# A change to a kernel

A Trainium2 kernel in Tile. Each change is traced through the code before it is run; then its result is given, and at the end why.

## The inputs

From the reference program:

~~~python
kernel_name = 'mk_gnn_resnorm_d1_gnn_r16_4ca5b6'
~~~

The reference program's inputs, by name, type and shape:

~~~text
x: float32 [3125, 768]
src: int32 [53125]
dst: int32 [53125]
edge_type_3: int32 [53125]
L0_gnn_W1: float32 [3, 768, 768]
L0_gnn_q1: float32 [768, 4]
L0_gnn_k1: float32 [768, 4]
L0_gnn_b1: float32 [768]
L0_gnn_W2: float32 [3, 768, 768]
L0_gnn_q2: float32 [768, 1]
L0_gnn_k2: float32 [768, 1]
L0_gnn_b2: float32 [768]
~~~

## The kernel

This version passes the check below. Parts that the changes do not touch are left out, as marked.

~~~python
from bisect import bisect_right
from contextlib import ExitStack
import concourse.bass as bass
import concourse.tile as tile
from concourse import mybir
from concourse._compat import with_exitstack
from concourse.masks import make_identity
F32 = mybir.dt.float32
F32R = mybir.dt.float32r
F16 = mybir.dt.float16
BF = mybir.dt.bfloat16
I32 = mybir.dt.int32
AF = mybir.ActivationFunctionType
ALU = mybir.AluOpType
AX = mybir.AxisListType
ENG = mybir.EngineType
PSUM = bass.MemoryType.PSUM
DRAM = bass.MemoryType.DRAM
P = 128
NEG_SLOPE = 0.2
EPS = 1e-16
# ... lines 22 to 27 stand in the diff
        self.engine, self.cycles, self.done = engine, 0, []
    def add(self, i, to, moving):
        n = 1
        for k in to.shape[1:]:
            n *= k
        if moving.dtype == F32:
            n *= 4
            if to.shape[0] <= 32:
                n //= 4
        self.cycles += max(n, 64)
        self.done.append((self.cycles, i.ins.name))
        return i
    def matmul(self, to, weights, moving, **more):
        return self.add(self.engine.matmul(to, weights, moving, **more), to, moving)
    def transpose(self, to, a, unit):
        return self.add(self.engine.transpose(to, a, unit), to, a)
    def before(self, cycles):
        i = bisect_right(self.done, (cycles, "~"))
        return self.done[i - 1][1] if i else None
def _index(ap):
    return bass.IndirectOffsetOnAxis(ap=ap, axis=0)
SL = 17
CAP = SL * P
SLF = 14
FRONT = 256
BACK = CAP + P + 256
WINDOW = ((0,), (0,), (0,), (0, 1), (0, 1), (1,), (1,), (1,), (1, 2), (1, 2), (2,), (2,), (2, 3), (2, 3), (3,), (3,),
          (3,))
NARROW = ((0,), (0, 1), (0, 1), (1, 2), (1, 2), (2,), (2, 3), (3,), (3, 4), (3, 4), (4, 5), (4, 5), (5, 6), (5, 6),
          (6, 7), (6, 7), (7,))
WHOLE = 2
CUT = 8
STEPS2 = {"first": (8.4, 9, 9.05, 11.3, 11.35, 17.4),
          "second": (16.35, 17.5, 17.55, 19.8, 19.85, 25.9),
          "f": (-4, 5),
          "marks": 3,
          "h": (26.1, 26.15, 34.6, 34.7, 38.7, 38.8, 38.85),
          "d": ((43.2, 45.2, 20), (45.5, 47, 16), (51.7, 53.7, 20), (54, 55.5, 16)),
          "copy": 0.1,
          "tail": 1,
          "move": 3.3,
          "warm": (9, 6),
          "w2": 17.05}
STEPS3 = {"f": -13,
          "marks": -5,
          "q": (-19, -17.27, -3.5, -2),
          "s": (1.9, 2.2, 2.35, 2.4, 5.6, 5.7, 9.5),
          "round": 0.9,
# ... lines 76 to 92 left out
):
    nc = tc.nc
    N, D = x.shape
    R = layers[0]["W"].shape[0]
    E = src.shape[0]
# ... lines 98 to 102 left out
    H1 = l1["H"]
    F1 = D // H1
    EP = 125
    ET = E // EP
    assert EP * ET == E and D % P == 0 and H1 == 4 and l2["H"] == 1 and R == 3
# ... lines 108 to 113 left out
    LL = FRONT + E + BACK
    NK = (NB - 1) * SL + SLF
    V, S, G, T = nc.vector, nc.scalar, nc.gpsimd, Counted(nc.tensor)
    OOB = float(1 << 20)
    dram = ctx.enter_context(tc.tile_pool(name="fdram", bufs=1, space=DRAM))
    keep = ctx.enter_context(tc.tile_pool(name="keep", bufs=1))
    first_rows = {0: 0, 1: 1, 2: 2}
    ed_d = dram.tile([4, LL], F32, name="ed_d")
# ... lines 122 to 128 left out
    ident = keep.tile([P, P], F32, name="fident")
    make_identity(nc, ident)
    row = keep.tile([P, P], F32, name="frow")
    G.iota(row, pattern=[[1, P]], base=0, channel_multiplier=0, allow_small_or_imprecise_dtypes=True)
# ... lines 133 to 167 left out
    class Buffers:
        def __init__(self, more):
            w = [("W", i) for i in range(R * DT)]
            self.waiting = w[:DT] + [("x", b) for b in range(2)]
            for m in range(DT // 2, R * DT // 2):
                self.waiting += w[2 * m:2 * m + 2] + [("T", 2 * m), ("T", 2 * m + 1)]
# ... lines 174 to 176 left out
            self.at = {}
            self.go()
        def __getitem__(self, key):
            return self.rows[self.at[key]]
        def free(self, *key):
            self.spare.append(self.at.pop(key))
            self.go()
        def go(self):
            while self.waiting and (self.spare or self.waiting[0][0] == "x"):
# ... lines 186 to 196 left out
                self.at[key] = self.spare.pop(0)
# ... lines 198 to 211 left out
    def prepare(work, pools, wide, half):
        def tile_(dt):
            return work.tile([EP, ET], dt, name="e", bufs=6)
        di, si, ti = tile_(I32), tile_(I32), tile_(I32)
        for t, a in ((di, dst), (si, src), (ti, etype)):
            nc.scalar.dma_start(t, a.rearrange("(p t) -> p t", p=EP))
        cnt = work.tile([EP, 2], F32, name="cnt")
        pad = work.tile([4, FRONT], F32, name="pad")
        padb = work.tile([1, FRONT], BF, name="padb")
        front = work.tile([4, FRONT], F32, name="front")
        V.memset(pad, -BIG)
        V.memset(pad[0:3], 8192.0 * BIG)
        V.memset(front, -BIG)
        V.memset(padb, 0.0)
        ones = work.tile([EP, 1], F32, name="ones")
        V.memset(ones, 1.0)
        yield
        def store(to, t):
            G.dma_start(to[FRONT:FRONT + E].rearrange("(p t) -> p t", p=EP), t)
        dB = tile_(F32)
        V.tensor_scalar(dB, di, BIG, None, op0=ALU.mult)
        store(ed_d[1], dB)
        G.dma_start(ed_d[:, :FRONT], front)
        n = BACK // FRONT
        G.dma_start(ed_d[:, FRONT + E:].rearrange("r (c k) -> r c k", c=n),
                    pad[:, None, :].to_broadcast([4, n, FRONT]))
        G.dma_start(dr_d[:, :FRONT], padb)
        G.dma_start(dr_d[:, FRONT + E:].rearrange("r (c k) -> r c k", c=n),
                    padb[:, None, :].to_broadcast([1, n, FRONT]))
        yield
        yield
        rx = tile_(F32)
        V.scalar_tensor_tensor(rx, si, float(R), ti, op0=ALU.mult, op1=ALU.add)
        store(ed_d[0], rx)
        yield
        win = wide[:EP, :ET + P]
        c = ed_d[1:2, FRONT:FRONT + 1]
        G.dma_start(win, bass.AP(tensor=c.tensor, offset=c.offset, ap=[[ET, EP], [1, ET + P]]))
        yield
        tf = tile_(F32)
        V.tensor_copy(tf, ti)
        store(ed_d[2], tf)
        yield
        yield
        dr = half[:EP, :ET]
        V.tensor_single_scalar(di, di, P - 1, op=ALU.bitwise_and)
        V.tensor_copy(dr, di)
        store(dr_d[0], dr)
        yield
        yield
        yield
        junk = tile_(F32)
        V.tensor_tensor(junk, dB, win[:, 1:ET + 1], op=ALU.is_gt)
# ... lines 265 to 271 stand in the diff
        df = tile_(F32)
        V.tensor_sub(df, dB, win[:, 1:ET + 1])
        store(ed_d[3], df)
        yield
        yield
        pc = pools[0].tile([P, 512], F32, name="pT", bufs=1)
        T.matmul(pc[:1, :2], ones, cnt, start=True, stop=True)
        V.tensor_copy(bad, pc[:1, :2])
        yield
    def times(to, a, parts):
        for f in range(DT // 2):
            for i, t in enumerate(parts):
                for c in range(2):
                    o = 32 * (2 * i + c)
                    T.matmul(to[o:o + 32, :P], a[:, DT // 2 * i + f, :], t[:, f, c * P:(c + 1) * P], start=(f == 0),
                             stop=(f == DT // 2 - 1))
    def heads(t, r):
        k, r = divmod(r, WHOLE)
        return (weights[k][s][:, t, r * RW:(r + 1) * RW].rearrange("p (h f) -> p h f", h=H1) for s in range(2))
    def weights_kq(buf, work, psum, kqr, kqs, split, piece, rows_out, more):
        V.memset(kqs, 0.0)
        V.tensor_copy(kqs[:, :, 0:8], kqr.rearrange("p t s h -> p t (s h)"))
        def warm(n):
            bank = psum.tile([P, 512], F32, name="bank", bufs=2)
            for _ in range(n):
                T.matmul(bank[:, :P], ident, ident, start=True, stop=True)
        parts = {}
        def turn(m):
            r, t = divmod(2 * m, DT)
            made = parts[m] = []
            if r == 0:
                for i in range(2):
                    pt = psum.tile([P, 2, 512], F32, name="pt", bufs=2)
                    for c in range(2):
                        for f in range(DT // 2):
                            T.transpose(pt[:, c, f * P:(f + 1) * P], buf["W", 2 * m + c][:, (3 * i + f) * P:(3 * i + f + 1) * P],
                                        ident)
                    made.append(pt)
            for i in range(2):
                if r == 0:
                    to = work.tile([P, DT // 2, 2 * P], F32, name="t", bufs=4)
                    (V.tensor_copy if i else S.copy)(
                        to.rearrange("p f (c n) -> p c f n", c=2),
                        made[i][:, :, :DT // 2 * P].rearrange("p c (f n) -> p c f n", f=DT // 2))
                    made[i] = to
                else:
                    made.append(buf["T", 2 * m + i].rearrange("p (f n) -> p f n", f=DT // 2))
            for c in (range(2) if m != 2 else (1, 0)):
# ... lines 320 to 328 left out
        def product(m):
            r, t = divmod(2 * m, DT)
            pk = psum.tile([P, 512], F32, name="bank", bufs=2)
            times(pk, kqs, parts.pop(m))
            if r > 0:
                for i in range(2):
                    buf.free("T", 2 * m + i)
            sm = work.tile([P, P], F32, name="sm", bufs=2)
            S.copy(sm, pk[:, :P])
            prod[m] = r, t, sm
        def place(r, t, sm):
            pb = psum.tile([P, 2, 512], F32, name="pt", bufs=2)
            T.transpose(pb[:, 0, :P], sm, ident)
            parts = pb[:, 0, :P].rearrange("p (g k) -> p g k", g=4)[:, :, :8]
            g = work.tile([P, 2, 8], F32, name="g16", bufs=2)
            V.tensor_copy(g, parts[:, 2:4])
            w = pb[:, 1, :16].rearrange("p (c k) -> p c k", c=2)
            V.tensor_add(w, g, parts[:, 0:2])
            k, o = divmod(r, WHOLE)
            for a, (hi, lo) in ((w[:, :, :H1], [m[:, t:t + 2, o * RW + F1:(o + 1) * RW:CW] for m in weights[k]]),
                                (w[:, :, H1:], [m[:, t:t + 2, RW + r:WB:R] for m in weights[1]])):
                V.tensor_copy(hi, a)
                V.tensor_sub(lo, a, hi.bitcast(F32))
        def placed(m):
            place(*prod.pop(m))
        warm(STEPS2["warm"][0])
        turn(0)
        turn(1)
        product(0)
        warm(STEPS2["warm"][1])
        turn(2)
        product(1)
        warm(STEPS2["warm"][1])
        placed(0)
        product(2)
        placed(1)
        placed(2)
        split(1)
        for r in range(1, R):
            m = 3 * r
            for j in range(4):
                piece()
                rows_out(1)
                if j < 3:
                    turn(m + j)
                    product(m + j)
                if j > 0:
                    placed(m + j - 1)
                if r == 1:
                    more(1)
    def base(b):
        return SLF + (b - 1) * SL if b else 0
    def slots(b):
# ... lines 382 to 387 stand in the diff
        if b in first_rows:
            i = rfirst[:, first_rows[b]]
        return G.indirect_dma_start(out=to, out_offset=None, in_=tab, in_offset=_index(i[:, j:j + 1]),
                                    bounds_check=NP * R - 1, oob_is_err=False)
    reached = {}
    whole_dep = mybir.DependencyInfo(mybir.DependencyClass.Sync, mybir.DependencyReason.DATA)
    def paced(i, stage, b, j, ahead, waits=True):
        if j == 0:
            reached[stage, b] = T.cycles
        if waits and (stage, b - 1) in reached and b > 1:
            a, e = reached[stage, b - 1], reached[stage, b]
            name = T.before((e if ahead < 0 else a) + (j + ahead) * (e - a) / SL)
            tc.add_manual_dep(i.ins, name, whole_dep, reason="the gathers keep the pace of the products")
    def start(b, into):
        if b == 0:
            return 0
        if b not in into:
            into[b] = nc.sync.value_load(starts[0:1, 0, b:b + 1], min_val=0, max_val=E)
        return into[b]
    def nodes(b, t):
        if b == 0:
            return t[0:P]
        return t[bass.ds(nc.sync.value_load(starts[0:1, 1, b:b + 1], min_val=0, max_val=N), P)]
    def at(t, rw, off, ap, s):
        c = t[rw:rw + 1, bass.ds(s + (FRONT + off), 1)]
        return bass.AP(tensor=c.tensor, offset=c.offset, ap=ap)
    a_st = {}
    edge_rows = []
    c_st = {}
    xs = {}
    def c_load(work, b):
        r0 = start(b, regs)
        n = slots(b)
        nx = work.tile([P, 1], F32, name="nx", bufs=1)
        nc.sync.dma_start(nx, at(ed_d, 1, n * P, [[0, P], [1, 1]], r0))
        dw = work.tile([SL, P], F32, name="dw", bufs=1)
        nc.sync.dma_start(dw[:n], at(ed_d, 1, 0, [[P, n], [1, P]], r0))
        c_st[b] = nx, dw
    def a_load(pre, b):
        s = a_st[b] = {}
        r0 = start(b, regs)
        s["T"] = edge_rows[b % 2]
        nc.sync.dma_start(s["T"][:3 * SL], at(ed_d, 0, 0, [[LL, 3], [P, SL], [1, P]], r0))
    def s_load(b, parts):
        s = a_st[b]
        r0 = start(b, regs)
        s["sT"] = []
        a = 0
        for t in parts:
            n = min(t.shape[-1] // P, SL - a)
            nc.sync.dma_start(t[:, :n * P], at(dr_d, 0, a * P, [[0, P], [1, n * P]], r0))
# ... lines 439 to 441 left out
    def q_at(b):
        a_st[b]["at"] = nodes(b, q1_d)
    def q_load(b, to):
        a_st[b]["q"] = to
        nc.sync.dma_start(to, a_st[b].pop("at"))
# ... lines 447 to 461 left out
    def d_products(groups, due):
        turns = 0
        for b, p in groups:
# ... lines 465 to 468 left out
            for t in range(DT):
                for s, w in ((0, 0), (0, 1), (1, 0)):
                    T.matmul(po[:, :n], xt[b][:, s, t, :], weights[k][w][:, t, f:f + n], start=(i == 0),
# ... lines 472 to 496 left out
    def phase1(pre, work, psum, left, due, more):
        st = a_st
# ... lines 499 to 502 left out
        def a_index(b):
            s = st[b]
            t = s["pi"] = work.tile([P, 64], F32, name="pi", bufs=2)
            for i in range(2):
                for j in range(4):
                    V.transpose(t[32 * j:32 * j + 32, 32 * i:32 * i + 32],
                                s["T"][32 * i:32 * i + 32, 32 * j:32 * j + 32])
        def a_index2(b):
            pT = st[b]["pi"]
# ... lines 512 to 520 left out
            if by_gather(b):
                d = work.tile([P, SL], F32, name="qd", bufs=2)
                V.scalar_tensor_tensor(d, pT[:, c:2 * c], R / BIG, pT[:, 2 * c:3 * c], op0=ALU.mult, op1=ALU.add)
                st[b]["qi"] = work.tile([P, SL], I32, name="qi", bufs=7)
                V.tensor_add(st[b]["qi"], d, inv)
        def by_gather(b):
            return b < GB - 1 and b % 5 != 4
        def q_gather(b, j):
            n = (b + 1) * P * R
            G.indirect_dma_start(out=pall[:, b, j, :], out_offset=None, in_=q1r_d[:n, :],
                                 in_offset=_index(st[b]["qi"][:, j:j + 1]), bounds_check=n - 1, oob_is_err=False)
        counts = work.tile([32, 32], F32, name="counts", bufs=1)
        V.memset(counts, 0.0)
        def c_next(b):
# ... lines 535 to 547 left out
            c, m = (slice(b + i, b + i + 1) for i in (0, 1))
# ... lines 549 to 558 left out
            more = work.tile([1, 2], F32, name="more", bufs=1)
# ... lines 560 to 571 left out
        def a_q(b):
            s = st[b]
            a = 0
            for t in s["parts"]:
                n = min(t.shape[-1], CAP - a)
                V.tensor_scalar(t[:, :n], t[:, :n], cols[:, b:b + 1], None, op0=ALU.is_equal)
                a += n
        def a_oh(b):
            s = st[b]
            s["oh"] = work.tile([P, SL, R * 3], F32, name="oh", bufs=1)
            V.tensor_tensor(s["oh"], rel[:, b, :, None].to_broadcast([P, SL, R * 3]),
                            rel3.rearrange("p r s -> p (r s)")[:, None, :].to_broadcast([P, SL, R * 3]),
                            op=ALU.is_equal)
        def a_q2(b):
            s = st[b]
# ... lines 587 to 589 left out
            for j in range(SL):
                T.matmul(pq[:, j // hs, (j % hs) * nq:(j % hs + 1) * nq], s["sT"][j],
                         s["q"], start=True, stop=True)
            s["pq"] = pq
        def a_q3(b):
            s = st[b]
# ... lines 596 to 624 left out
        def w_load(i):
# ... lines 626 to 630 left out
            for p, at, n in feature_rows(t):
                nc.scalar.dma_start(w2[i][p:p + n], l2["W"][r, at:at + n, :])
# ... lines 633 to 694 left out
        for p, (r, f, n) in enumerate(((0, 0, HW), (0, HW, D - HW), (1, 0, HW), (1, HW, D - HW))):
            when(TAIL + 4 * p + 5, second_weights, r, f, n)
        for c in range(2):
            when(TAIL + 10 + 8 * c, second_kq, c)
        for n in range(2, max(max(ev), 6 * NB) + 1):
            if n < 10:
                more(2)
            for f, a in ev.get(n, ()):
                f(*a)
            next(left, None)
            while len(due) > (n < 6 * NB - EARLY - 1):
                d_row(outs[len(outs_used) % len(outs)], work, *due.pop(0))
                outs_used.append(0)
    def w2_rows():
        return extra.rearrange("p n f -> p (n f)")[:, :DT * D].rearrange("p (t f) -> p t f", t=DT)
    def w2_load(i):
        t, p = divmod(64 * i, P)
        nc.sync.dma_start(w2_rows()[p:p + 64, t], l2["W"][WHOLE, 64 * i:64 * i + 64, :])
    def phase2(work, psum):
        bias1 = work.tile([P, F1], F32, name="fbias1", bufs=1)
        def bias_load():
            for h in range(H1):
                nc.sync.dma_start(bias1[32 * h:32 * h + 32],
                                  l1["b"][None, h * F1:(h + 1) * F1].to_broadcast([32, F1]))
        ring = [(shared, i) for i in range(9)] + [(extra, i) for i in range(NX)]
        banks[:] = [psum.tile([P, 512], F32, name=f"po{i}", bufs=1) for i in range(2)]
        rows = [work.tile([P, RW], F32, name=f"r2_{i}", bufs=1) for i in range(WHOLE)]
        tails = [work.tile([P, 4], F32, name=f"t2_{i}", bufs=1) for i in range(2)]
        for t in [t[:, D:] for t in rows] + tails:
            V.memset(t, 0.0)
            V.memset(t[:, 1:2], 1.0)
        als = [work.tile([P, SL + 2, H1], F32, name=f"al{i}", bufs=1) for i in range(2)]
        for t in als:
            V.memset(t, 0.0)
        st = {}
        blk = {}
        landed = {}
        def row_at(k):
            t, i = ring[k % len(ring)]
            return t[:, i, :]
        def gather(k):
            b, j = slot(k)
            i = gather_rows(row_at(k), tab1, b, j)
            paced(i, 2, b, j, -5.5)
            landed[b, j] = i.ins.name
        def part(b, u):
            return (0, CUT) if u == 0 else (CUT, slots(b))
        def places(b, u):
            r = range(*part(b, u))
# ... lines 744 to 751 stand in the diff
                st["a", b] = work.tile([P, SL, H1], F32, name="a", bufs=2)
            a = st["a", b]
            i, e = (0, CUT + 1) if u == 0 else (CUT + 1, slots(b))
            for i_, e_, g in stretches(ring, lambda j: base(b) + j, i, e):
                key = g.rearrange("p n (h f) -> p n h f", h=H1)[:, :, :, F1]
                V.tensor_add(a[:, i_:e_], pall[:, b, i_:e_], key)
                V.memset(key, 1.0)
            V.scalar_tensor_tensor(als[b % 2][:, 1 + i:1 + e], a[:, i:e], NEG_SLOPE, a[:, i:e], op0=ALU.mult, op1=ALU.max)
        def turn(b, u):
# ... lines 761 to 780 stand in the diff
            n = e.shape[0]
            T.transpose(st["pa", b, u][:, 3 * P:3 * P + n], e, ident[:n, :n])
        def marks(b):
            o = st["marks", b] = work.tile([P, 24, 32], F32, name="marks", bufs=1)
            n = 0
            for u in range(2):
                at_ = places(b, u)
                i = 0
                while i < len(at_):
                    e, (j, t) = i, at_[i]
                    while e < len(at_) and at_[e] == (j + e - i, t):
                        e += 1
                    V.tensor_tensor(o[:, n + i:n + e, :], row[:, None, 32 * t:32 * t + 32].to_broadcast([P, e - i, 32]),
                                    dl[:, b, j:j + e - i, None].to_broadcast([P, e - i, 32]), op=ALU.is_equal)
                    i = e
                n += len(at_)
        def weigh(b, u):
            a, e_ = part(b, u)
            n = H1 * (e_ - a)
            sel = st["sel", b, u] = work.tile([P, 13, H1, 32], F32, name="sel", bufs=2)
            p = st.pop(("pa", b, u))[:, 3 * P:3 * P + n].rearrange("p (j h) -> p j h", h=H1)
            at_ = places(b, u)
            off = u * len(places(b, 0))
            i = 0
            while i < len(at_):
                e, j = i, at_[i][0]
                while e < len(at_) and at_[e][0] == j + e - i:
                    e += 1
                V.tensor_tensor(sel[:, i:e], st["marks", b][:, off + i:off + e, None, :].to_broadcast([P, e - i, H1, 32]),
                                p[:, j - a:j - a + e - i, :, None].to_broadcast([P, e - i, H1, 32]), op=ALU.mult)
                i = e
        def sums(b, u):
            if u == 0:
                blk[b] = {"acc": [None, None]}
            acc = blk[b]["acc"]
            every = sorted(places(b, 0)) + sorted(places(b, 1))
            mine = places(b, u)
            sel = st.pop(("sel", b, u))
            for j, t in sorted(mine):
                c = t // 2
                own = [x for x in every if x[1] // 2 == c]
                if (j, t) == own[0]:
                    acc[c] = psum.tile([P, 512], F32, name=f"acc{c}", bufs=1)
                last = [x for x in every if x[1] == t][-1]
                for h in range(H1):
                    i_ = T.matmul(acc[c][32 * h:32 * h + 32, t % 2 * CW:(t % 2 + 1) * CW], sel[:, mine.index((j, t)), h, :],
                                  row_at(base(b) + j)[:, h * CW:(h + 1) * CW], start=((j, t) == own[0]),
                                  stop=((j, t) == last), skip_group_check=True)
# ... lines 829 to 860 left out
        def busy(n):
            po = banks[0]
            for _ in range(n):
                T.matmul(po[:, :P], ident, ident, start=True, stop=True)
        def turned(s, c):
            for t in range(4):
                T.transpose(s["pt"][:, c, t * P:(t + 1) * P], s["y"][:, t, c * P:(c + 1) * P], ident)
        def high_parts(s, c):
# ... lines 869 to 873 left out
            for u in range(2):
                p = slice(64 * u, 64 * u + 64)
                S.copy(hT[p, 0, H1:], pt[p, u::2])
        def low_parts(s, c):
# ... lines 878 to 882 left out
            for u in range(2):
                p = slice(64 * u, 64 * u + 64)
# ... lines 885 to 909 left out
        def d_products(b):
            s = blk[b]
            hT = s["hT"]
            for p, (f, n) in enumerate(PIECES2):
                po = s["po", p] = banks[p % 2]
                i = 0
                for t in range(DT):
                    for k, w in ((0, 0), (0, 1), (1, 0)):
                        T.matmul(po[:, :n], hT[:, k, t, :], weights[0][w][:, t, f:f + n], start=(i == 0),
# ... lines 919 to 954 left out
        for b in range(NB):
            at_0 = base(b + 1) - SL
            when(max(at_0 + STEPS2["marks"], 0.5), marks, b)
            for u, name in enumerate(("first", "second")):
# ... lines 959 to 964 left out
            for i, (a, e, m) in enumerate(STEPS2["d"]):
# ... lines 966 to 981 left out
    def phase3(work, psum):
# ... lines 983 to 988 left out
        als = [work.tile([P, SL + 3], F32, name=f"al2_{i}", bufs=1) for i in range(2)]
        for t in als:
            V.memset(t, 0.0)
        blk = {b: {} for b in range(NB)}
        st = {}
        stored = []
        landed = {}
        one = work.tile([P, P], F32, name="one", bufs=1)
        V.memset(one, 1.0)
        def places(b):
            w = [list(x) for x in NARROW[:slots(b)]]
            w[-1] += range(w[-1][-1] + 1, 8)
            return [(j, x[0]) for j, x in enumerate(w)] + [(j, t) for j, x in enumerate(w) for t in x[1:]]
# ... lines 1002 to 1011 left out
            o = [[x for x in sorted(places(b)) if x[1] // 2 == t] for t in range(4)]
            return [[x[i] for x in o if i < len(x)] for i in range(max(map(len, o)))]
        def row_at(k):
            t, i = ring[k % len(ring)]
            return t[:, i, :]
        near = work.tile([P, NB, SL], F32, name="near", bufs=1)
        V.tensor_single_scalar(near, dl, 255.0, op=ALU.min)
        whole = work.tile([P, 2, NB, SL], F32, name="whole", bufs=1)
        V.tensor_scalar(whole[:, 0], rel, float(WHOLE), 256.0, op0=ALU.is_equal, op1=ALU.mult)
        V.tensor_scalar(whole[:, 1], whole[:, 0], -1.0, 256.0, op0=ALU.mult, op1=ALU.add)
        for u in range(2):
            V.tensor_add(whole[:, u], whole[:, u], near)
        n_places = max(len(places(b)) for b in range(2))
        code = work.tile([P, NB, n_places], F32, name="code", bufs=1)
        for g, b in ((slice(0, 1), 0), (slice(1, NB), 1)):
            for a, e, j, t in runs(b):
                V.tensor_single_scalar(code[:, g, a:e], whole[:, t % 2, g, j:j + e - a], -16.0 * t, op=ALU.add)
        wide = [min(x[0], 6) for x in NARROW]
        asked = work.tile([P, NB, SL], F32, name="asked", bufs=1)
        V.scalar_tensor_tensor(asked, rel, 256.0, near, op0=ALU.mult, op1=ALU.add)
        for j in range(SL):
            if wide[j]:
                V.tensor_single_scalar(asked[:, :, j], asked[:, :, j], -16.0 * wide[j], op=ALU.add)
        span = 32 + 16 * (8 - wide[SLF - 1] - 2)
        node = work.tile([P, R, span], F32, name="node", bufs=1)
        for r in range(R):
            V.tensor_single_scalar(node[:, r], row[:, :span], 256.0 * r, op=ALU.add)
        bank = psum.tile([P, 512], F32, name="bc", bufs=1)
        dense = psum.tile([P, 2, 512], F32, name="D", bufs=1)
        wanted = bank[:, 448:480]
        for k in range(2):
            V.tensor_single_scalar(wanted[:, 16 * k:16 * k + 16], row[:, :16], 256.0 * k, op=ALU.add)
        half = work.tile([P, 2], F32, name="half", bufs=1)
        hi = work.tile([P, 1], I32, name="hi", bufs=1)
        V.tensor_copy(hi, col)
        V.tensor_single_scalar(hi, hi, 16, op=ALU.bitwise_and)
        V.tensor_single_scalar(half[:, 1:2], hi, 0.0, op=ALU.is_gt)
        V.tensor_single_scalar(half[:, 0:1], hi, 0.0, op=ALU.is_equal)
        both = [work.tile([P, P], F32, name=f"both{u}", bufs=1) for u in range(2)]
        id4 = ident.rearrange("p (t s i) -> p t s i", s=2, i=16)
        for u in range(2):
            V.memset(both[u], 0.0)
            V.tensor_add(both[u].rearrange("p (t s i) -> p t s i", s=2, i=16)[:, :, u, :], id4[:, :, 0, :],
                         id4[:, :, 1, :])
        def gather(k):
            b, j = slot(k)
            i = gather_rows(row_at(k), tab2, b, j)
            paced(i, 3, b, j, 4, j % 4 == 1)
# ... lines 1060 to 1067 stand in the diff
            for r in range(R):
                S.activation(s["qd"][:, r], ident, AF.Copy, scale=q2f[:, b, r:r + 1])
        def a_q2(b):
            s = blk[b]
            pq = s["pq"] = bank
            T.matmul(pq[:, :R * P], one, s["qd"].rearrange("p r n -> p (r n)"), start=True, stop=True)
        def a_q3(b, a, e):
            s = blk[b]
            if a == 0:
                s["qe"] = work.tile([P, SL], F32, name="qe", bufs=2)
            q = s["pq"][:, :R * P].rearrange("p (r n) -> p r n", r=R)
            for j in range(a, e):
                n = span if (b == 0 and j == SLF - 1) else 32
                n0 = 16 * wide[j]
                junk = work.tile([P, R, span], F32, name="junk", bufs=2)[:, :, :n]
                V.scalar_tensor_tensor(junk, node[:, :, :n], asked[:, b, j:j + 1], q[:, :, n0:n0 + n],
                                       op0=ALU.is_equal, op1=ALU.mult, accum_out=s["qe"][:, j:j + 1])
        def a_alpha(b):
            s = blk[b]
            a = work.tile([P, SL], F32, name="a", bufs=2)
            for i, e, g in stretches(ring, lambda j: base(b) + j, 0, slots(b)):
                V.tensor_add(a[:, i:e], s["qe"][:, i:e], g[:, :, D])
            if slots(b) < SL:
                V.tensor_copy(a[:, slots(b):], s["qe"][:, slots(b):])
            al = als[b % 2]
# ... lines 1093 to 1110 stand in the diff
        def a_back(b):
            s = blk[b]
            T.transpose(s["pa"][:, 3 * P:3 * P + SL], s["e"], ident[:SL, :SL])
        def marks(b):
            n = len(places(b))
            o = blk[b]["marks"] = work.tile([P, 32, 32], F32, name="marks", bufs=2)
            V.tensor_tensor(o[:, :n], wanted[:, None, :].to_broadcast([P, n, 32]),
                            code[:, b, :n, None].to_broadcast([P, n, 32]), op=ALU.is_equal)
        def weigh(b):
            o = blk[b]["marks"]
            p = blk[b]["pa"][:, 3 * P:3 * P + SL]
            at_ = places(b)
            a = 0
            while a < len(at_):
                e, j = a, at_[a][0]
                while e < len(at_) and at_[e][0] == j + e - a:
                    e += 1
                u = o[:, a:e]
                V.tensor_tensor(u, u, p[:, j:j + e - a, None].to_broadcast([P, e - a, 32]), op=ALU.mult)
                a = e
        def sums(b, i):
            s = blk[b]
            if i == 0:
                s["acc"] = [psum.tile([P, 2, 512], F32, name=f"acc{u}", bufs=1) for u in range(2)]
            at_ = places(b)
            for o in turns(b)[i:i + 1]:
                for c in range(2):
                    for j, w in o:
                        u = w % 2
                        t = w // 2
                        own = [x for x in sorted(at_) if x[1] == w]
                        m = T.matmul(s["acc"][u][32 * t:32 * t + 32, c, :HALF + 2 * c], s["marks"][:, at_.index((j, w)), :],
                                     row_at(base(b) + j)[:, c * HALF:][:, :HALF + 2 * c], start=((j, w) == own[0]),
                                     stop=((j, w) == own[-1]))
                        tc.declare_no_dep(m.ins, landed[b, j], reason="the scores of this slot wait for its rows")
        def r_own(b, c):
            s = blk[b]
            if c == 0:
                s["A"] = work.tile([P, 2, HALF], F32, name="A", bufs=1)
            S.activation(s["A"][:, c], s["acc"][0][:, c, :HALF], AF.Identity, scale=half[:, 1:2])
        def r_other(b, c):
            s = blk[b]
            V.scalar_tensor_tensor(s["A"][:, c], s["acc"][1][:, c, :HALF], half[:, 0:1], s["A"][:, c],
                                   op0=ALU.mult, op1=ALU.add)
        def r_zc(b):
            s = blk[b]
            s["z"] = work.tile([P, 2], F32, name="z", bufs=2)
            for u in range(2):
                V.tensor_copy(s["z"][:, u:u + 1], s["acc"][u][:, 1, HALF + 1:HALF + 2])
        def r_z(b):
            s = blk[b]
            for u in range(2):
                T.matmul(bank[:, 384:385], both[u], s["z"][:, u:u + 1], start=(u == 0), stop=(u == 1))
# ... lines 1164 to 1174 left out
        def r_turn(b, c):
            s = blk[b]
            for t in range(3):
                T.transpose(dense[:, 1 - c, t * P:(t + 1) * P], s["A"][:, c, t * P:(t + 1) * P], ident)
        def halves(a):
            return a.rearrange("p (a s i) -> p a s i", s=2, i=16)
        def r_high(b, c):
# ... lines 1182 to 1184 left out
            f = slice(c * HALF, (c + 1) * HALF)
# ... lines 1186 to 1192 left out
        def d_products(b):
            s = blk[b]
            for f, n in ((512, D - 512), (0, 512)):
                for t in range(DT):
                    T.matmul(s["D"][:, f:f + n], s["AT"][:, t * P:(t + 1) * P], w2[:, t, f:f + n], start=(t == 0),
# ... lines 1198 to 1216 left out
        def windows2(out_):
            T.matmul(bank[:1, 384:385], out_, rel3[:, 1, 0:1], start=True, stop=True)
# ... lines 1219 to 1268 left out
        for b in range(NB):
            e = base(b) + slots(b)
            t = STEPS3
            for i, (k, f, m) in enumerate(zip(t["q"], (a_q, a_q2, a_q3, a_q3), ((), (), (0, 9), (9, SL)))):
# ... lines 1273 to 1299 left out
    with tc.manual_schedule():
        with tc.tile_pool(name="share", bufs=1) as pool:
# ... lines 1302 to 1306 left out
            with tc.tile_pool(name="wbuf", bufs=1) as wbuf:
                weights[0] = [wbuf.tile([P, DT, WA], F32R, name=f"wa{s}") for s in "HL"]
                with tc.tile_pool(name="wrest", bufs=1) as wrest, tc.tile_pool(name="pre", bufs=1) as pre:
# ... lines 1310 to 1315 left out
                    for i in range(2):
                        edge_rows.append(pre.tile([64, P], F32, name=f"T{i}"))
# ... lines 1318 to 1323 left out
                    with tc.tile_pool(name="work0", bufs=1) as work, tc.tile_pool(
# ... lines 1325 to 1343 left out
                    with tc.tile_pool(name="work1", bufs=1) as work, tc.tile_pool(
# ... lines 1345 to 1348 left out
                with tc.tile_pool(name="exbuf", bufs=1) as exbuf:
                    extra = exbuf.tile([P, NX, RW], F32, name="extra")
                    with tc.tile_pool(name="work2", bufs=1) as work, tc.tile_pool(
# ... lines 1352 to 1354 left out
                    with tc.tile_pool(name="work3", bufs=1) as work, tc.tile_pool(
# ... lines 1356 to 1369 left out
):
    nc = tc.nc
    N, D = x.shape
    R = layers[0]["W"].shape[0]
    E = src.shape[0]
# ... lines 1375 to 1378 left out
    EP = 125
    ET = E // EP
    assert EP * ET == E and D % P == 0
# ... lines 1382 to 1384 left out
    assert GG * GJ == ET
    dram = ctx.enter_context(tc.tile_pool(name="dram", bufs=1, space=DRAM))
    const = ctx.enter_context(tc.tile_pool(name="const", bufs=1))
    wpool = ctx.enter_context(tc.tile_pool(name="wpool", bufs=1))
    ident = const.tile([P, P], F32, name="ident")
    make_identity(nc, ident)
    ident16 = const.tile([P, P], BF, name="ident16")
    nc.vector.tensor_copy(ident16, ident)
    row = const.tile([P, P], F32, name="row")
    nc.gpsimd.iota(row, pattern=[[1, P]], base=0, channel_multiplier=0,
                   allow_small_or_imprecise_dtypes=True)
# ... lines 1396 to 1404 left out
    def load_weights(ly):
        H = ly["H"]
# ... lines 1407 to 1417 left out
    def attention_weights(ly, w, kq, work, psum):
        H = ly["H"]
        for r in range(R):
            for t in range(DT):
                wT = work.tile([P, DT, P], F32, name="wT")
                for g in range(2):
                    pt = psum.tile([P, 512], F32, name="pt")
                    for j in range(3):
                        nc.tensor.transpose(pt[:, j * P:(j + 1) * P], w[:, t, r, g, j * P:(j + 1) * P], ident)
# ... lines 1427 to 1432 left out
    def table_rows(ly, work):
        H = ly["H"]
        F = D // H
        rows = [work.tile([P, D + 2 * H], F32, name=f"row{i}", bufs=1) for i in range(3)]
        for t in rows:
            nc.vector.memset(t[:, 0:H * (F + 1)].rearrange("p (h f) -> p h f", h=H)[:, :, F:F + 1], 1.0)
        return rows
    def dense(ly, block, w, rows, tab, qtab, work, psum, before=None):
        H = ly["H"]
        F = D // H
# ... lines 1443 to 1447 left out
        for b in range(NB):
# ... lines 1449 to 1453 left out
            for g in range(2):
                pt = psum.tile([P, 512], F32, name="pt")
                for j in range(3):
                    nc.tensor.transpose(pt[:, j * P:(j + 1) * P], xb[:, (3 * g + j) * P:(3 * g + j + 1) * P], ident)
                nc.scalar.copy(xT[:, 3 * g:3 * g + 3, :].rearrange("p a b -> p (a b)"), pt[:, :3 * P])
            qt = work.tile([P, R, 4], F32, name="qt", bufs=2)
            for r in range(R):
                o = rows[n_rows % 3]
                n_rows += 1
                for c in range(2):
# ... lines 1464 to 1469 left out
                    else:
                        to = o[:, c * HC * (F + 1):(c + 1) * HC * (F + 1)].rearrange(
                            "p (h f) -> p h f", h=HC)[:, :, :F]
# ... lines 1473 to 1481 left out
    def count_edges(prep):
        srci = prep.tile([EP, ET], I32, name="srci")
        dsti = prep.tile([EP, ET], I32, name="dsti")
        eti = prep.tile([EP, ET], I32, name="eti")
# ... lines 1486 to 1492 left out
        blk = prep.tile([EP, ET], I32, name="blk")
        nc.vector.tensor_single_scalar(blk, dsti, 7, op=ALU.logical_shift_right)
        erec = prep.tile([EP, ET, 4], I32, name="erec")
# ... lines 1496 to 1499 left out
        oh = prep.tile([EP, NB, ET], BF, name="oh")
        nc.vector.tensor_tensor(oh, blk[:, None, :].to_broadcast([EP, NB, ET]),
                                row[:EP, :NB, None].to_broadcast([EP, NB, ET]), op=ALU.is_equal)
        s = prep.tile([EP, NB, ET], F32, name="s")
# ... lines 1504 to 1511 left out
        nc.vector.tensor_copy(cnt, s[:, :, ET - 1])
# ... lines 1513 to 1517 left out
    def place_edges(prep, psum, erec, oh, s, cnt, below, ones):
# ... lines 1519 to 1533 left out
        nc.vector.tensor_add(s, s, base[:, :, None].to_broadcast([EP, NB, ET]))
        nc.vector.tensor_mul(s, s, oh)
        place = prep.tile([EP, ET], F32, name="place")
        nc.vector.tensor_reduce(place, s.rearrange("p b t -> p t b"), AX.X, ALU.add)
        pi = prep.tile([EP, ET], I32, name="pi")
        nc.vector.tensor_copy(pi, place)
        lo = prep.tile([EP, ET], I32, name="lo")
        hi = prep.tile([EP, ET], I32, name="hi")
        nc.vector.tensor_single_scalar(lo, pi, P - 1, op=ALU.bitwise_and)
        nc.vector.tensor_single_scalar(hi, pi, 7, op=ALU.logical_shift_right)
        to = prep.tile([EP, ET], I32, name="to")
        nc.vector.scalar_tensor_tensor(to, lo, float(NS), hi, op0=ALU.mult, op1=ALU.add)
        scattered = []
        for t in range(ET):
# ... lines 1548 to 1562 left out
        for b in range(NB):
            at, end = start[:, b:b + 1], start[:, b + 1:b + 2]
            nc.vector.scalar_tensor_tensor(sb, ks, at, sb, op0=ALU.is_ge, op1=ALU.add)
            nc.vector.scalar_tensor_tensor(first, ks, at, first, op0=ALU.is_equal, op1=ALU.add)
            nc.vector.scalar_tensor_tensor(last, ks1, end, last, op0=ALU.is_equal, op1=ALU.add)
        nc.vector.tensor_scalar(first, first, -4.0 * BIG, None, op0=ALU.mult)
        nc.vector.tensor_scalar(last, last, -float(NOWHERE), float(NOWHERE), op0=ALU.mult, op1=ALU.add)
        nc.vector.scalar_tensor_tensor(last, sb, float(P), last, op0=ALU.mult, op1=ALU.add)
        nc.vector.tensor_scalar(dest, last, col, None, op0=ALU.add)
        return scattered
    def read_slots(prep, psum, scattered):
# ... lines 1574 to 1578 left out
        for k0 in range(0, NSP, P):
# ... lines 1580 to 1582 left out
            nc.tensor.transpose(pd[:m, :], dl[:, k0:k0 + m], ident)
# ... lines 1584 to 1588 left out
    def edges(ly, tab, qtab, agg, work, psum):
        H = ly["H"]
        F = D // H
# ... lines 1592 to 1598 left out
        st = {}
        def load(k):
            if k % GRP == 0:
                st["drow"] = work.tile([P, GRP, P], BF, name="drow", bufs=3)
                nc.sync.dma_start(st["drow"], drow_d[k:k + GRP, :][None, :, :].to_broadcast([P, GRP, P]))
# ... lines 1604 to 1607 left out
            st[k] = {"g": g, "q": q, "drow": st["drow"][:, k % GRP, :]}
        def scores(k):
            s = st[k]
# ... lines 1611 to 1614 left out
            nc.vector.tensor_scalar(sT, s["drow"], col, None, op0=ALU.is_equal)
# ... lines 1616 to 1618 left out
            nc.vector.tensor_scalar(sel, row, dl[:, k:k + 1], None, op0=ALU.is_equal)
            s.update(al=al, sT=sT, pen=pen, sel=sel)
        def by_node(k):
            s = st[k]
            pa = psum.tile([P, H, P], F32, name="pa", bufs=2)
            for h in range(H):
                nc.tensor.matmul(pa[:, h, :], s["al"][:, h:h + 1].to_broadcast([P, P]), ident, is_transpose=True,
                                 start=(h == 0), stop=False, skip_group_check=True)
            nc.tensor.matmul(pa, ident16, s["pen"][:, None, :].to_broadcast([P, H, P]), start=False, stop=True,
                             skip_group_check=True)
            s.update(pa=pa)
        def maxima(k):
            s = st[k]
            tm = work.tile([P, H], F32, name="tm", bufs=2)
            nc.vector.tensor_reduce(tm, s["pa"], AX.X, ALU.max)
# ... lines 1634 to 1642 left out
        def by_edge(k):
            s = st[k]
# ... lines 1645 to 1647 left out
        def weights(k):
            s = st[k]
# ... lines 1650 to 1657 left out
        def sums(k):
            s = st[k]
# ... lines 1660 to 1665 left out
            else:
                c = F + 1
# ... lines 1668 to 1673 left out
        def gather_up(k):
            s = st[k]
# ... lines 1676 to 1681 left out
            else:
                c = F + 1
# ... lines 1684 to 1689 left out
        def store(k):
            i = nc.gpsimd.indirect_dma_start(out=agg, out_offset=_index(dest[:, k:k + 1]), in_=st.pop(k)["acc"],
# ... lines 1692 to 1702 left out
    def per_node(ly, n, a, plus, work):
        H = ly["H"]
        F = D // H
        rz = work.tile([P, H], F32, name="rz", bufs=3)
        a3 = a[:, :H * (F + 1)].rearrange("p (h f) -> p h f", h=H)
        nc.vector.tensor_scalar(rz[:n], a3[:n, :, F], EPS, None, op0=ALU.add)
        nc.vector.reciprocal(rz[:n], rz[:n])
        y = work.tile([P, D], F32, name="y", bufs=3)
        for h in range(H):
            f = slice(h * F, (h + 1) * F)
            nc.vector.scalar_tensor_tensor(y[:n, f], a3[:n, h, :F], rz[:n, h:h + 1], plus[:n, f],
# ... lines 1714 to 1728 left out
    with tc.tile_pool(name="prep", bufs=1) as prep, tc.tile_pool(name="dwork", bufs=2) as work, tc.tile_pool(
# ... lines 1730 to 1746 left out
    with tc.tile_pool(name="ework", bufs=2) as work, tc.tile_pool(name="epsum", bufs=2, space=PSUM) as psum:
        w2, kq2 = load_weights(l2)
        edges(l1, tab1, qtab1, agg1, work, psum)
    with tc.tile_pool(name="dwork2", bufs=2) as work, tc.tile_pool(name="dpsum2", bufs=2, space=PSUM) as psum:
# ... lines 1751 to 1767 left out
    with tc.tile_pool(name="ework2", bufs=2) as work, tc.tile_pool(name="epsum2", bufs=2, space=PSUM) as psum:
        edges(l2, tab2, qtab2, agg2, work, psum)
    with tc.tile_pool(name="fwork", bufs=3) as work:
# ... lines 1771 to 1827 left out
~~~

## The check

Each version is built for the chip and then run in the instruction-level simulator with its race detector on. The run must end, and the outputs must be finite and agree with the reference within bounds. A version can fail by a data race, a semaphore race, a deadlock, NaN or inf, wrong values, a read of memory that it has not written, or a refusal by the build. The simulator fills memory that was never written with NaN and refuses most reads of bytes that still belong to an earlier tile. Tile gives a tile its slot at its first write; tiles of one tag take their slots in the order in which the code first writes them, while other ready work may be reordered; a deadlock over slots is found when the kernel is built.

## Change 1, to the kernel above

~~~diff
--- before.py
+++ after.py
@@ -22,6 +22,7 @@
 LN_EPS = 1e-5
 BIG = float(2**100)
 NOWHERE = 1 << 13
+REACH = 64
 GRP = 8
 class Counted:
     def __init__(self, engine):
@@ -265,7 +266,7 @@
         V.tensor_reduce(cnt[:, 0:1], junk, AX.X, ALU.add)
         yield
         yield
-        V.tensor_tensor(junk, dB, win[:, P:ET + P], op=ALU.is_equal)
+        V.tensor_tensor(junk, dB, win[:, REACH:ET + REACH], op=ALU.is_equal)
         V.tensor_reduce(cnt[:, 1:2], junk, AX.X, ALU.add)
         yield
         yield
@@ -382,6 +383,8 @@
         return SL if b else SLF
     def slot(k):
         return divmod(k - SLF + SL, SL) if k >= SLF else (0, k)
+    W3 = P + 2 * REACH
+    beside = ((0, slice(P - REACH, P)), (REACH, slice(0, P)), (REACH + P, slice(0, REACH)))
     regs = {}
     def gather_rows(to, tab, b, j):
         i = ridx[:, b]
@@ -744,8 +747,8 @@
             return [(j, WINDOW[j][0]) for j in r] + [(j, WINDOW[j][1]) for j in r if len(WINDOW[j]) > 1]
         def f_load(b, u):
             a, e = part(b, u)
-            f = st["f", b, u] = exbuf.tile([H1 * (SL - CUT), 3 * P + 1], F32, name="f", bufs=2)
-            nc.sync.dma_start(f[:H1 * (e - a)], at(ed_d, 3, a * P - P - 1, [[P, e - a], [0, H1], [1, 3 * P + 1]],
+            f = st["f", b, u] = exbuf.tile([H1 * (SL - CUT), W3 + 1], F32, name="f", bufs=2)
+            nc.sync.dma_start(f[:H1 * (e - a)], at(ed_d, 3, a * P - REACH - 1, [[P, e - a], [0, H1], [1, W3 + 1]],
                                                    start(b, regs)))
         def alpha(b, u):
             if u == 0:
@@ -761,20 +764,20 @@
             a, e = part(b, u)
             n = H1 * (e - a)
             pa = st["pa", b, u] = psum.tile([P, 512], F32, name=f"pa{u}", bufs=1)
-            for c in range(3):
-                T.transpose(pa[:n, c * P:(c + 1) * P],
-                            als[b % 2][:, a + c:e + c].rearrange("p j h -> p (j h)"), ident)
+            for c, (o, k) in enumerate(beside):
+                T.transpose(pa[:n, o:o + k.stop - k.start],
+                            als[b % 2][k, a + c:e + c].rearrange("p j h -> p (j h)"), ident[k, k])
         def scan(b, u):
             a, e_ = part(b, u)
             n = H1 * (e_ - a)
             pa, f = st["pa", b, u], st.pop(("f", b, u))[:n]
-            F = work.tile([H1 * (SL - CUT), 3 * P], F32, name="F", bufs=1)[:n]
-            V.tensor_tensor_scan(F, f[:, 0:3 * P], pa[:n, :3 * P], -3e38, op0=ALU.add, op1=ALU.max)
-            B = work.tile([H1 * (SL - CUT), 2 * P], F32, name="B", bufs=1)[:n]
-            V.tensor_tensor_scan(B[:, ::-1], f[:, P + 1:3 * P + 1][:, ::-1], F[:, P:3 * P][:, ::-1], -3e38,
+            F = work.tile([H1 * (SL - CUT), W3], F32, name="F", bufs=1)[:n]
+            V.tensor_tensor_scan(F, f[:, 0:W3], pa[:n, :W3], -3e38, op0=ALU.add, op1=ALU.max)
+            B = work.tile([H1 * (SL - CUT), P + REACH], F32, name="B", bufs=1)[:n]
+            V.tensor_tensor_scan(B[:, ::-1], f[:, REACH + 1:W3 + 1][:, ::-1], F[:, REACH:][:, ::-1], -3e38,
                                  op0=ALU.add, op1=ALU.max)
             e = st["e", b, u] = work.tile([H1 * (SL - CUT), P], F32, name="e", bufs=2)[:n]
-            V.tensor_sub(e, pa[:n, P:2 * P], B[:, :P])
+            V.tensor_sub(e, pa[:n, REACH:REACH + P], B[:, :P])
             S.activation(e, e, AF.Exp)
         def back(b, u):
             e = st.pop(("e", b, u))
@@ -1060,8 +1063,8 @@
             landed[b, j] = i.ins.name
         def f_load(b):
             s = blk[b]
-            s["f"] = exbuf.tile([H1 * (SL - CUT), 3 * P + 1], F32, name="f", bufs=2)[:SL]
-            nc.sync.dma_start(s["f"], at(ed_d, 3, -P - 1, [[P, SL], [1, 3 * P + 1]], start(b, regs)))
+            s["f"] = exbuf.tile([H1 * (SL - CUT), W3 + 1], F32, name="f", bufs=2)[:SL]
+            nc.sync.dma_start(s["f"], at(ed_d, 3, -REACH - 1, [[P, SL], [1, W3 + 1]], start(b, regs)))
         def a_q(b):
             s = blk[b]
             s["qd"] = work.tile([P, R, P], F32, name="qd", bufs=1)
@@ -1093,18 +1096,18 @@
             V.scalar_tensor_tensor(al[:, 1:SL + 1], a, NEG_SLOPE, a, op0=ALU.mult, op1=ALU.max)
         def a_turn(b):
             pa = blk[b]["pa"] = psum.tile([P, 512], F32, name="pa", bufs=1)
-            for c in range(3):
-                T.transpose(pa[:SL, c * P:(c + 1) * P], als[b % 2][:, c:c + SL], ident)
+            for c, (o, k) in enumerate(beside):
+                T.transpose(pa[:SL, o:o + k.stop - k.start], als[b % 2][k, c:c + SL], ident[k, k])
         def a_scan(b):
             s = blk[b]
             pa, f = s["pa"], s["f"]
-            F = work.tile([SL, 3 * P], F32, name="F", bufs=1)
-            V.tensor_tensor_scan(F, f[:, 0:3 * P], pa[:SL, :3 * P], -3e38, op0=ALU.add, op1=ALU.max)
-            B = work.tile([SL, 2 * P], F32, name="B", bufs=1)
-            V.tensor_tensor_scan(B[:, ::-1], f[:, P + 1:3 * P + 1][:, ::-1], F[:, P:3 * P][:, ::-1], -3e38,
+            F = work.tile([SL, W3], F32, name="F", bufs=1)
+            V.tensor_tensor_scan(F, f[:, 0:W3], pa[:SL, :W3], -3e38, op0=ALU.add, op1=ALU.max)
+            B = work.tile([SL, P + REACH], F32, name="B", bufs=1)
+            V.tensor_tensor_scan(B[:, ::-1], f[:, REACH + 1:W3 + 1][:, ::-1], F[:, REACH:][:, ::-1], -3e38,
                                  op0=ALU.add, op1=ALU.max)
             s["e"] = work.tile([SL, P], F32, name="e", bufs=2)
-            V.tensor_sub(s["e"], pa[:SL, P:2 * P], B[:, :P])
+            V.tensor_sub(s["e"], pa[:SL, REACH:REACH + P], B[:, :P])
         def a_exp(b):
             e = blk[b]["e"]
             S.activation(e, e, AF.Exp)
~~~

### Trace

1. The hunks, in order.
- `REACH = 64`: a new constant.
- `prepare`: the second compare reads `win[:, 64:ET+64]` in place of `win[:, 128:ET+128]`; it feeds `cnt[:, 1:2]`, then `bad`.
- `W3 = 256`; `beside = ((0, 64:128), (64, 0:128), (192, 0:64))`.
- Phase 2 `f_load`: tag `f` in `exbuf` narrows from 385 to 257 columns; the DRAM offset becomes `a*P - 65`.
- Phase 2 `turn`: three transposes into PSUM tile `pa{u}` at columns 0:64, 64:192, 192:256, with partition-sliced `als` and `ident[k, k]`.
- Phase 2 `scan`: `F` is 256 wide, `B` 192 wide; `e` reads `pa[:n, 64:192]`.
- Phase 3 `f_load`, `a_turn`, `a_scan`: the same changes on tags `f`, `pa`, `F`, `B` with 17 rows.

2. The degree test. `win` holds `ET + P` columns, so `64:ET+64` lies inside what the DMA writes. `dB[p, t] == win[p, t+64]` counts edges whose destination equals the one 64 places later, that is, nodes with more than 64 edges. If the count is non-zero, `bad` changes; what reads `bad` is left out. With no such node, a run of equal destinations reaches at most 63 places either way, which a 64-edge margin covers.

3. The `f` loads. Column c of row j is `ed_d[3]` at edge `r0 + (a+j)*128 - 65 + c`. For b = 0, a = 0, j = 0 the first read is at `FRONT - 65 = 191`, inside the front pad written by `G.dma_start(ed_d[:, :FRONT], front)`. The new range per row is −65 to +191 around the slot start; the old was −129 to +255. The new reads are a subset of the old. Both phases use shape `[36, 257]` under one tag.

4. Scan alignment. `pa` column c stands for edge `slot start - 64 + c`: columns 0:64 are partitions 64:128 of the previous slot (`als` column `a+0`), 64:192 the slot itself, 192:256 partitions 0:64 of the next. `ed_d[3][i]` is `dB[i] - dB[i+1]`. Forward: `f[c]` is edge `-65 + c`, the boundary just before `pa` column c, as required. Backward: `B[i]` pairs with `F[64+i]` (edge i) and `f[65+i]` (edge i), the boundary after edge i. The widths are `65:257` = 192, `F[:, 64:]` = 192, `B` = 192. `e = pa[:n, 64:192] - B[:, :128]` lines up on edges 0 to 127. Columns 0:256 of `pa` are all written before the scan. `back` writes `3*P:3*P+n`, at most 384:420, clear of them. The arithmetic is consistent.

5. Legality of the sliced transposes. With c = 0, both operands start at partition 64 and span 64 rows; `ident[64:128, 64:128]` is a 64×64 identity. The Trainium skill, "TensorE: Matmul & The Clock Gate", states that the tile's row position follows the operands' start partition at 0/32/64/96 and the column position follows the output's start. Here the row is 64 and the column 0, both allowed. Outputs: `[n, 64]`, `[n, 128]`, `[n, 64]`, with n = 32 for u = 0, 36 (24 when b = 0) for u = 1, and 17 in phase 3. Shapes agree with the slices.

6. Row tiles and banks. The three transposes, back to back on TensorE, for `turn(0, 0)`:
- c = 0: array rows 64–127, writes `pa0[:32, 0:64]`.
- c = 1: array rows 0–127, writes `pa0[:32, 64:192]`.
- c = 2: array rows 0–63, writes `pa0[:32, 192:256]`.

`pa0` is `[128, 512]` fp32, 2 KiB per partition, exactly one bank. All three outputs start at partition 0, so they share quadrant 0 of that bank. Before the change all three ran on rows 0–127, one row tile. Now c = 0 sits on row tile 64 and c = 2 on row tile 0, two disjoint 64-row tiles, and c = 1 also starts at row 0, a different position from c = 0.

7. Does anything order c = 0 against the later two? Their columns are disjoint, so no data dependence joins them, and their inputs come from the same earlier VectorE writes of `als`, so no new wait falls between them. Tile gives two TensorE instructions queue order only, which is not enough across row tiles of one tiling mode writing one bank and quadrant. The Trainium skill, "PSUM — Partial Sum Buffer", states that different row tiles cannot access one bank at the same time, that software must synchronise them, and that two such writes of one tiling mode into one bank and quadrant raise the collision error. The printed `turn` and `a_turn` hold no manual dependence, no drain and no separate PSUM tile per piece.

8. Does the full-height c = 1 separate c = 0 from c = 2? The Trainium skill, "TensorE: Matmul & The Clock Gate", states that matmuls start and end in program order, and also that one's drain overlaps the next one's fill. That order does not say c = 0 has finished writing before a later one begins. c = 1 shares array rows with both neighbours, which may keep the half-height pair apart in time on the chip; the Trainium skill does not say whether a full-height matmul between two row tiles counts as synchronisation. No semaphore orders the row-64 write with the row-0 writes into the bank, so the pair stays unordered on the printed lines.

9. Phase 3 repeats the pattern: `pa[:17, 0:64]` from rows 64–127, `pa[:17, 192:256]` from rows 0–63, one bank, quadrant 0, for every b up to `NB - 1`.

10. Remaining places. Written-bits: each output region is written once and nothing accumulates onto it, so cleared bits change no value. `Counted.add` now counts fewer cycles for the 64-wide outputs; `paced` picks other earlier instruction names through `T.before`, which moves timing only. Space shrinks in `f`, `F` and `B`. `als` is fully set by `V.memset(t, 0.0)`, so the sliced reads find written bytes.

11. Weighing. Indices, shapes, bounds and space close. The open fault is TensorE writes from different row tiles into one PSUM bank with nothing but queue order between them, first met at `turn(0, 0)` in phase 2 and present on every schedule. The doubt is whether the middle full-height transpose is taken as a separator; if so, the version would pass. A refusal at build over the same pattern ranks below. The forecast is a PSUM bank conflict reported as a data race.

Verdict before the run: it fails with a data race (chance of passing: 40 in 100).

### Result

The version failed with a data race.

~~~text
PsumBankConflict: PSUM bank conflict (core 0): PE WRITE(pa0_6623) and the earlier PE WRITE(pa0_6623) both use PSUM bank 2, partitions 0-31, and nothing orders them: the earlier instruction is PE instruction #3182 and engine PE is only synchronized with PE instructions through #3181. PSUM collision: two Tensor Engine matmuls from different row tiles (stationary operands at SBUF partitions 64 and 0, tiling mode 64x128) write the same PSUM bank quadrant (partitions 0-31 and 0-31) without ordering. The PE array runs different row tiles of one tiling mode concurrently; on trn2 this is NRT error 1004 (PSUM_COLLISION) at 4 or more fp32 columns per matmul and silently wrong sums at 1-2 columns.
Prior Instruction I-6624 :  PE Matmult wait:S[DVE_49]>=1051 out=[dt.float32@pa0_6623_set:[[512, 32], [1, 64]]] in=[dt.float32@fident_68_set+8256:[[128, 64], [1, 64]], dt.float32@al0_6571_set+4864:[[76, 64], [1, 32]]] start_tensor_calc=True stop_tensor_calc=True is_transpose=True tile_size=(64, 32) tile_position=(64, 0) 
Current Instruction I-6626 :  PE Matmult out=[dt.float32@pa0_6623_set+192:[[512, 32], [1, 64]]] in=[dt.float32@fident_68_set:[[128, 64], [1, 64]], dt.float32@al0_6571_set+8:[[76, 64], [1, 32]]] start_tensor_calc=True stop_tensor_calc=True is_transpose=True tile_size=(64, 32) tile_position=(0, 0)  update:S[PE_49]+=3
~~~

## Trying a fix

Steps 6 to 8 found it: I-6624 is c = 0 at tile_position (64, 0), I-6626 is c = 2 at (0, 0), unordered in bank 2. Full-height transposes supply one row tile; the scans select their 256 columns. Phase 3's `a_turn` needs the same.

~~~diff
--- before.py
+++ after.py
@@ -385,5 +385,4 @@
         return divmod(k - SLF + SL, SL) if k >= SLF else (0, k)
     W3 = P + 2 * REACH
-    beside = ((0, slice(P - REACH, P)), (REACH, slice(0, P)), (REACH + P, slice(0, REACH)))
     regs = {}
     def gather_rows(to, tab, b, j):
@@ -765,7 +764,7 @@
             n = H1 * (e - a)
             pa = st["pa", b, u] = psum.tile([P, 512], F32, name=f"pa{u}", bufs=1)
-            for c, (o, k) in enumerate(beside):
-                T.transpose(pa[:n, o:o + k.stop - k.start],
-                            als[b % 2][k, a + c:e + c].rearrange("p j h -> p (j h)"), ident[k, k])
+            for c in range(3):
+                T.transpose(pa[:n, c * P:(c + 1) * P],
+                            als[b % 2][:, a + c:e + c].rearrange("p j h -> p (j h)"), ident)
         def scan(b, u):
             a, e_ = part(b, u)
@@ -773,10 +772,10 @@
             pa, f = st["pa", b, u], st.pop(("f", b, u))[:n]
             F = work.tile([H1 * (SL - CUT), W3], F32, name="F", bufs=1)[:n]
-            V.tensor_tensor_scan(F, f[:, 0:W3], pa[:n, :W3], -3e38, op0=ALU.add, op1=ALU.max)
+            V.tensor_tensor_scan(F, f[:, 0:W3], pa[:n, P - REACH:2 * P + REACH], -3e38, op0=ALU.add, op1=ALU.max)
             B = work.tile([H1 * (SL - CUT), P + REACH], F32, name="B", bufs=1)[:n]
             V.tensor_tensor_scan(B[:, ::-1], f[:, REACH + 1:W3 + 1][:, ::-1], F[:, REACH:][:, ::-1], -3e38,
                                  op0=ALU.add, op1=ALU.max)
             e = st["e", b, u] = work.tile([H1 * (SL - CUT), P], F32, name="e", bufs=2)[:n]
-            V.tensor_sub(e, pa[:n, REACH:REACH + P], B[:, :P])
+            V.tensor_sub(e, pa[:n, P:2 * P], B[:, :P])
             S.activation(e, e, AF.Exp)
         def back(b, u):
@@ -1097,16 +1096,16 @@
         def a_turn(b):
             pa = blk[b]["pa"] = psum.tile([P, 512], F32, name="pa", bufs=1)
-            for c, (o, k) in enumerate(beside):
-                T.transpose(pa[:SL, o:o + k.stop - k.start], als[b % 2][k, c:c + SL], ident[k, k])
+            for c in range(3):
+                T.transpose(pa[:SL, c * P:(c + 1) * P], als[b % 2][:, c:c + SL], ident)
         def a_scan(b):
             s = blk[b]
             pa, f = s["pa"], s["f"]
             F = work.tile([SL, W3], F32, name="F", bufs=1)
-            V.tensor_tensor_scan(F, f[:, 0:W3], pa[:SL, :W3], -3e38, op0=ALU.add, op1=ALU.max)
+            V.tensor_tensor_scan(F, f[:, 0:W3], pa[:SL, P - REACH:2 * P + REACH], -3e38, op0=ALU.add, op1=ALU.max)
             B = work.tile([SL, P + REACH], F32, name="B", bufs=1)
             V.tensor_tensor_scan(B[:, ::-1], f[:, REACH + 1:W3 + 1][:, ::-1], F[:, REACH:][:, ::-1], -3e38,
                                  op0=ALU.add, op1=ALU.max)
             s["e"] = work.tile([SL, P], F32, name="e", bufs=2)
-            V.tensor_sub(s["e"], pa[:SL, REACH:REACH + P], B[:, :P])
+            V.tensor_sub(s["e"], pa[:SL, P:2 * P], B[:, :P])
         def a_exp(b):
             e = blk[b]["e"]
~~~

All three transposes again use array rows 0-127, so no two row tiles meet in the bank. Columns 64:320 of `pa` are the edges -64 to 191 that `f` covers, and `back` still starts at column 384. The cycle counts return to those of the passing kernel. The narrow degree test, loads and scans stay. What remains is a fault the first message hid, such as a node with more than 64 edges taking a left-out path; that weighs little. Chance of passing: 91 in 100.

The patched version passed the check.

The run confirms that the patched version passes; it was not run on a chip. The patch cures the fault: every piece is transposed at full height. It gives up the shorter transposes and the packed 256-column layout of `pa`, and keeps the narrow degree test, `f` loads and scans. The `a_turn` hunk mends the same pattern, but no run tested it alone. What reads `bad` remains unseen.

## Why change 1 failed

The rule is in the message and in the Trainium skill, "PSUM — Partial Sum Buffer": row tiles of one tiling mode must not write one bank and quadrant unsynchronised. Before the change all three transposes used all 128 rows with `ident`, so they never ran as separate row tiles.

The skill gives error 1004 on a chip at 4 or more columns, and these write 64; whether the middle transpose keeps the pair apart on silicon was not tried.

The trace in hindsight. Steps 6 and 7 decided it, and they hold. The doubt of steps 8 and 11 is settled for the checker: the full-height transpose is no separator. The build did not refuse. Step 2 rested on left-out readers of `bad`; the patched version keeps that compare and the narrow loads, and passes. Step 9's repeat in `a_turn` was not reached by the failing run; the patched version removes it too.

To carry over. When a change slices the partitions of matmul or transpose operands, list each instruction's row start, height and output bank and quadrant. Two disjoint row tiles of one tiling mode writing one PSUM bank and quadrant need a wait or an explicit drain between them; program order, even with a full-height matmul in between, did not satisfy the check.
